# A change to a kernel

A Trainium2 kernel in Tile for eight cores. Each change is traced through the code before it is run; then its result is given, and at the end why.

## The inputs

From the reference program:

~~~python
kernel_name = 'mk_adj_preln_d1_adj_r2_a017d9'
_drawn_inputs = setup_float32
def setup_float32(seed: int=0):
    np.random.seed(seed)
    _w = jnp.asarray
    def _rec_inputs():
        import jax
        import jax.numpy as jnp
        _gk = jax.random.key(0)
        x = -0.0002928 + 1 * jax.random.normal(jax.random.fold_in(_gk, 1), (8192, 256), jnp.float32)
        _w = (1.0 + jnp.arange(8192, dtype=jnp.float32)) ** (-0.5)
        _w = _w / _w.mean()
        _pij = jnp.clip(0.000244141 * _w[:, None] * _w[None, :], 0.0, 1.0)
        _a = jax.random.uniform(jax.random.fold_in(_gk, 2), (8192, 8192)) < _pij
        _a = jnp.logical_or(_a, jnp.eye(8192, dtype=bool))
        _af = _a.astype(jnp.float32)
        _af = _af * jax.random.uniform(jax.random.fold_in(_gk, 3), (8192, 8192), jnp.float32, 0.05, 1)
        adj = _af
        return (x, adj)
    x, adj = _rec_inputs()
    def _L0_gnn_setup():
        import jax, jax.numpy as jnp
        import numpy as np
        EPS = 1e-08
        key = jax.random.key(0)
        k1, k2, k3, k4 = jax.random.split(key, 4)
        N, IN, OUT = (4096, 256, 256)
        x = jax.random.normal(k1, (N, IN), dtype=jnp.float32)
        adj = jax.random.uniform(k2, (N, N), dtype=jnp.float32)
        W = jax.random.normal(k3, (OUT, IN), dtype=jnp.float32) * (1.0 / np.sqrt(IN))
        b = jax.random.normal(k4, (OUT,), dtype=jnp.float32) * 0.01
        return {'x': x, 'adj': adj, 'W': W, 'b': b}
    _L0_gnn_all = _L0_gnn_setup()
    _L0_gnn_in = {k: v for k, v in _L0_gnn_all.items() if k in ('W', 'b')}
    del _L0_gnn_all
    return {'x': x, 'adj': adj, 'L0_gnn_W': _L0_gnn_in['W'], 'L0_gnn_b': _L0_gnn_in['b']}
def setup_float32(seed=0):
    import zlib
    import numpy as np
    out = dict(_drawn_inputs(seed))
    spreads = {}
    factors = {'L0_gnn_b': 7.393}
    for name, (base, spread) in spreads.items():
        noise = np.random.default_rng([zlib.crc32(name.encode()), seed]).standard_normal(out[name].shape)
        drawn = base * np.exp(spread * noise) if base else spread * noise
        out[name] = jnp.asarray(drawn.astype(out[name].dtype))
    for name, factor in factors.items():
        out[name] = (out[name] * factor).astype(out[name].dtype)
    return out
def setup_inputs():
    return {k: jnp.asarray(v).astype(jnp.bfloat16) for k, v in setup_float32(0).items()}
~~~

## The kernel

This version passes the check below.

~~~python
from concourse import mybir
import concourse.bass as bass
from concourse.masks import make_identity
BF = mybir.dt.bfloat16
F32 = mybir.dt.float32
AF = mybir.ActivationFunctionType
ALU = mybir.AluOpType
ENG = mybir.EngineType
D = 256
NK = 8
NU = 16
NSEND = 2 * NU + NK
GROUP = [list(range(8))]
def input_shard_spec():
    rows = (("core_a", "core_b", "hbm"), None)
    return {"adj": rows, "x": rows}
def plan():
    t_load = [5.7 + (u > 0) * 0.8 + 3.2 * u + 0.75 * max(0, u - 1) for u in range(NU)]
    t_deg = [t + 4.3 for t in t_load]
    t_z = [t + 3.5 for t in t_deg]
    t_tr = [t + 4.2 for t in t_load]
    todo = {m: list(range(NU)) for m in range(NK)}
    begun = set()
    items = [[] for _ in range(NU + 1)]
    t, nxt, c = 0.0, 0, 0.535
    while any(todo.values()):
        while nxt < NU and t_deg[nxt] <= t + 0.5 * c:
            t = max(t, t_deg[nxt]) + 0.2
            nxt += 1
        best = None
        for m in range(NK):
            if not todo[m] or t_tr[2 * m + 1] > t or (m % 2 and m - 1 not in begun):
                continue
            u = todo[m][0]
            if t_z[u] > t:
                continue
            left = len(todo[m]) if nxt < NU or t < t_z[NU - 1] else 1000 - m
            if best is None or left > best[0]:
                best = (left, m, u)
        if best is None:
            t += 0.1
            continue
        _, m, u = best
        todo[m].pop(0)
        begun.add(m)
        items[nxt].append((m, u))
        t += c
    return items
def kernel(tc, ins, outs):
    nc = tc.nc
    adj, x, W, bvec = ins["adj"], ins["x"], ins["L0_gnn_W"], ins["L0_gnn_b"]
    out = outs[0]
    obuf = nc.dram_tensor("obuf", [NK, 8, 128, D], BF)
    items = plan()
    with tc.sbuf_pool(name="res", bufs=1) as res, \
         tc.sbuf_pool(name="natp", bufs=3) as natp, \
         tc.sbuf_pool(name="junkp", bufs=1) as junkp, \
         tc.sbuf_pool(name="work", bufs=2) as work, \
         tc.psum_pool(name="accp", bufs=1) as accp, \
         tc.psum_pool(name="psp", bufs=1) as psp, \
         tc.manual_schedule(engines={ENG.PE, ENG.DVE, ENG.Activation, ENG.SP, ENG.Pool}):
        adjT = [res.tile([128, 32, 128], F32, name=f"adjT{k}") for k in range(NK)]
        adjB = [t[:].bitcast(BF).rearrange("p b (i t) -> p b i t", t=2) for t in adjT]
        zr = [res.tile([128, 2, 2, D], BF, name=f"zr{u}") for u in range(NU)]
        acc = [accp.tile([128, 2, D], F32, name=f"acc{m}") for m in range(4)]
        xh = [res.tile([128, 4, D], BF, name=f"x{h}") for h in range(2)]
        xs = [xh[k // 4][:, k % 4] for k in range(NK)]
        z0s = [res.tile([128, D], BF, name=f"z0_{k}") for k in range(NK)]
        dis = res.tile([128, NK], F32, name="dis")
        nats = []
        def load_unit(u):
            nat = natp.tile([128, 2, 2048], BF, name="nat")
            nats.append(nat)
            for a in range(4):
                nc.sync.dma_start(
                    out=nat[32 * a:32 * a + 32],
                    in_=adj[64 * u:64 * u + 64, 2048 * a:2048 * a + 2048].rearrange("(I i) j -> i I j", i=32))
        x_v = x[:, :].rearrange("(h k p) d -> h p k d", p=128, k=4)
        w_nat = res.tile([128, 2, D], BF, name="w_nat")
        b_bc = res.tile([128, D], BF, name="b_bc")
        nc.sync.dma_start(out=xh[0][:], in_=x_v[0])
        nc.scalar.dma_start(out=w_nat[:], in_=W[:, :].rearrange("(o p) d -> p o d", p=128))
        load_unit(0)
        nc.sync.dma_start(out=xh[1][:], in_=x_v[1])
        load_unit(1)
        load_unit(2)
        nc.sync.dma_start(out=b_bc[:], in_=bvec[:].unsqueeze(0).to_broadcast([128, D]))
        eps5 = res.tile([128, 1], F32, name="eps5")
        nc.vector.memset(eps5[:], 1e-5)
        eps8 = res.tile([128, 1], F32, name="eps8")
        nc.vector.memset(eps8[:], 1e-8)
        warm = res.tile([128, 1], F32, name="warm")
        nc.scalar.activation(warm[:], eps5[:], AF.Sqrt)
        ident = res.tile([128, 128], BF, name="ident")
        make_identity(nc, ident[:])
        m32 = res.tile([128, 32], F32, name="m32")
        nc.vector.tensor_reduce(m32[:], ident[:].rearrange("p (b i) -> p i b", b=4),
                                axis=mybir.AxisListType.X, op=ALU.add)
        wT = res.tile([128, 2, D], BF, name="wT")
        wps = psp.tile([128, 2, D], BF, name="tp")
        for ii in range(2):
            for o in range(2):
                nc.tensor.transpose(wps[:, ii, 128 * o:128 * o + 128], w_nat[:, o, 128 * ii:128 * ii + 128], ident[:])
        nc.scalar.copy(wT[:], wps[:])
        rstd = [res.tile([128, 4], F32, name=f"rstd{h}") for h in range(2)]
        mv = [res.tile([128, 4, 2], F32, name=f"mv{h}") for h in range(2)]
        def stats(h):
            st = work.tile([128, 4, 6], F32, name="st", bufs=1)
            for k in range(4):
                nc.vector.bn_stats(st[:, k], xh[h][:, k])
            for k in range(4):
                nc.vector.bn_aggr(mv[h][:, k], st[:, k])
            nc.scalar.activation(rstd[h][:], mv[h][:, :, 1], AF.Sqrt, bias=eps5[:], scale=1.0)
            nc.vector.reciprocal(rstd[h][:], rstd[h][:])
        ys, yTs, zps = {}, {}, {}
        def prep_y(k):
            ys[k] = work.tile([128, D], BF, name="y", bufs=4)
            nc.vector.tensor_scalar(ys[k][:], xs[k], mv[k // 4][:, k % 4, 0:1], 0.0, op0=ALU.subtract, op1=ALU.max)
        def prep_t(p):
            tp = psp.tile([128, 2, 2, 128], BF, name="tp")
            for j in range(2):
                for ii in range(2):
                    nc.tensor.transpose(tp[:, j, ii], ys[2 * p + j][:, 128 * ii:128 * ii + 128], ident[:])
            yTs[p] = work.tile([128, 2, 2, 128], BF, name="yT")
            nc.scalar.copy(yTs[p][:], tp[:])
        def prep_m(p):
            zps[p] = psp.tile([128, 2, D], F32, name="zp", bufs=2)
            for j in range(2):
                for ii in range(2):
                    nc.tensor.matmul(zps[p][:, j], lhsT=yTs[p][:, j, ii], rhs=wT[:, ii], start=ii == 0, stop=ii == 1)
        def prep_z(p):
            for j in range(2):
                k = 2 * p + j
                nc.scalar.activation(z0s[k][:], zps[p][:, j], AF.Copy, scale=rstd[k // 4][:, k % 4:k % 4 + 1])
        stats(0)
        for k in range(4):
            prep_y(k)
        prep_t(0)
        prep_t(1)
        prep_m(0)
        prep_m(1)
        prep_z(0)
        started = [False] * NK
        def unit_product(m, u):
            bank = acc[m // 2]
            for b in range(2):
                for t in range(2):
                    st_ = (m % 2 == 0) and not started[m]
                    started[m] = True
                    nc.tensor.matmul(bank[:, m % 2], lhsT=adjB[m][:, 2 * u + b, :, t], rhs=zr[u][:, b, t],
                                     start=st_, stop=u == NU - 1 and b == 1 and t == 1, skip_group_check=True)
        with tc.collective(replica_groups=GROUP, shared_outs=[z[:] for z in zr] + [obuf[:]], sems=NU + NK + 1) as cc:
            sems = cc.sems
            def finish(m):
                nc.gpsimd.tensor_tensor(out=xs[m], in0=xs[m], in1=b_bc[:], op=ALU.add)
                nc.vector.scalar_tensor_tensor(out=xs[m], in0=acc[m // 2][:, m % 2], scalar=dis[:, m:m + 1],
                                               in1=xs[m], op0=ALU.mult, op1=ALU.add)
                n = cc.remote_dma_broadcast_einops(obuf[m], xs[m], remote_sem=sems[NU + m], local_sem=sems[NU + NK],
                                                   repeat="R p f -> S R p f")
                cc.wait_inc(sems[NU + m], n, acquire=[obuf[m]])
                nc.sync.dma_start(
                    out=out[:, :].rearrange("(R m c p) d -> m c R p d", R=8, m=NK, c=16)[m],
                    in_=obuf[m].rearrange("R (c p) d -> c R p d", c=16))
            done = [0] * NK
            def products(lst):
                for m, u in lst:
                    unit_product(m, u)
                    done[m] += 1
                    if done[m] == NU:
                        finish(m)
            for u in range(NU):
                k, h = u // 2, u % 2
                nat = nats[u]
                pa = work.tile([128, 2], F32, name="pa")
                pd = work.tile([128, 1], F32, name="pd")
                ja = junkp.tile([128, 2048], mybir.dt.uint8, name="ja")
                nc.scalar.activation(ja[:], nat[:, 0], AF.Copy, accum_out=pa[:, 0:1])
                ja = junkp.tile([128, 2048], mybir.dt.uint8, name="ja")
                nc.scalar.activation(ja[:, 0:1024], nat[:, 1, 0:1024], AF.Copy, accum_out=pa[:, 1:2])
                jd = junkp.tile([128, 1024], BF, name="jd")
                nc.vector.tensor_scalar(jd[:], nat[:, 1, 1024:], 1.0, None, op0=ALU.mult, op1=ALU.add,
                                        accum_out=pd[:])
                for I in range(2):
                    src = nat[:, I].bitcast(F32).rearrange("p (h b q) -> p b h q", h=2, q=16)
                    nc.vector.transpose(adjT[k][:, :, 64 * h + 32 * I:64 * h + 32 * I + 32], src)
                if u + 3 < NU:
                    load_unit(u + 3)
                if u == 0:
                    stats(1)
                    for kk in range(4, NK):
                        prep_y(kk)
                products(items[u])
                if h == 0:
                    dp = psp.tile([128, 1], F32, name="dp")
                b0 = 64 * h
                nc.tensor.matmul(dp[b0:b0 + 32], lhsT=m32[:], rhs=pa[:, 0:1], start=True, stop=True)
                nc.tensor.matmul(dp[b0 + 32:b0 + 64], lhsT=m32[:], rhs=pa[:, 1:2], start=True, stop=False)
                nc.tensor.matmul(dp[b0 + 32:b0 + 64], lhsT=m32[:], rhs=pd[:], start=False, stop=True)
                sq = work.tile([128, 1], F32, name="sq")
                nc.scalar.activation(sq[b0:b0 + 64], dp[b0:b0 + 64], AF.Sqrt, bias=eps8[b0:b0 + 64], scale=1.0)
                nc.vector.reciprocal(dis[b0:b0 + 64, k:k + 1], sq[b0:b0 + 64])
                z = z0s[k]
                nc.vector.tensor_scalar(z[b0:b0 + 64], z0s[k][b0:b0 + 64], dis[b0:b0 + 64, k:k + 1], None,
                                        op0=ALU.mult)
                n = 0
                for t in range(2):
                    n += cc.remote_dma_broadcast_einops(
                        zr[u][:, :, t], z[b0 + t:b0 + 64:2], remote_sem=sems[u], local_sem=sems[NU + NK],
                        repeat="R (b q) f -> S (R q) b f", sizes=dict(q=16))
                cc.wait_inc(sems[u], n, acquire=[zr[u][:]])
                if u == 1:
                    prep_z(1)
                    prep_t(2)
                    prep_m(2)
                elif u == 2:
                    prep_t(3)
                    prep_m(3)
                elif u == 3:
                    prep_z(2)
                elif u == 4:
                    prep_z(3)
            products(items[NU])
            cc.wait_inc(sems[NU + NK], NSEND * nc.gpsimd.remote_dma_broadcast_local_sem_inc, block_collective=True)
~~~

## The check

Each version is built for the chip and then run in the instruction-level simulator with its race detector on. The run must end, and the outputs must be finite and agree with the reference within bounds. A version can fail by a data race, a semaphore race, a deadlock, NaN or inf, wrong values, a read of memory that it has not written, or a refusal by the build. The simulator fills memory that was never written with NaN and refuses most reads of bytes that still belong to an earlier tile. Tile gives a tile its slot at its first write; tiles of one tag take their slots in the order in which the code first writes them, while other ready work may be reordered; a deadlock over slots is found when the kernel is built. The race detector takes semaphore waits and drains, with what follows from them, as order. Queue order serves between TensorE's matmuls and transposes, except in the row-tile case below; on another engine it does not order a compute instruction's write after an earlier compute instruction's read, whatever the distance. It also counts as data races, when nothing orders them, two engines on one PSUM bank and 32-partition quadrant, reads included; two matmuls from different row tiles of one tiling mode into one bank and quadrant; and two Pool instructions in which different Q7 cores both read or both write the same 16 partitions, the cores being counted from each operand's start partition. A wait on an engine's compute instruction covers its earlier compute instructions. Most reads of SBUF or PSUM bytes last written under another tensor's name are refused, padding included.

## Change 1, to the kernel above

~~~diff
--- before.py
+++ after.py
@@ -1,6 +1,8 @@
 from concourse import mybir
 import concourse.bass as bass
 from concourse.masks import make_identity
+from concourse.libnrt import ArmIdentity, PhysicalAddress
+from concourse.replica_groups import get_dma_mask_from_physical
 BF = mybir.dt.bfloat16
 F32 = mybir.dt.float32
 AF = mybir.ActivationFunctionType
@@ -9,14 +11,14 @@
 D = 256
 NK = 8
 NU = 16
-NSEND = 2 * NU + NK
 GROUP = [list(range(8))]
+ARMS = 128
 def input_shard_spec():
     rows = (("core_a", "core_b", "hbm"), None)
     return {"adj": rows, "x": rows}
 def plan():
-    t_load = [5.7 + (u > 0) * 0.8 + 3.2 * u + 0.75 * max(0, u - 1) for u in range(NU)]
-    t_deg = [t + 4.3 for t in t_load]
+    t_load = [5.2 + (u > 0) * 0.4 + (u > 1) * 0.8 + 3.2 * u + 0.75 * max(0, u - 1) for u in range(NU)]
+    t_deg = [t + 4.5 for t in t_load]
     t_z = [t + 3.5 for t in t_deg]
     t_tr = [t + 4.2 for t in t_load]
     todo = {m: list(range(NU)) for m in range(NK)}
@@ -50,39 +52,40 @@
     nc = tc.nc
     adj, x, W, bvec = ins["adj"], ins["x"], ins["L0_gnn_W"], ins["L0_gnn_b"]
     out = outs[0]
-    obuf = nc.dram_tensor("obuf", [NK, 8, 128, D], BF)
     items = plan()
+    phys = {ArmIdentity(k, n=ARMS).logical: k for k in range(ARMS)}
     with tc.sbuf_pool(name="res", bufs=1) as res, \
-         tc.sbuf_pool(name="natp", bufs=3) as natp, \
          tc.sbuf_pool(name="junkp", bufs=1) as junkp, \
          tc.sbuf_pool(name="work", bufs=2) as work, \
          tc.psum_pool(name="accp", bufs=1) as accp, \
          tc.psum_pool(name="psp", bufs=1) as psp, \
          tc.manual_schedule(engines={ENG.PE, ENG.DVE, ENG.Activation, ENG.SP, ENG.Pool}):
+        prep_pool = tc.sbuf_pool(name="prep", bufs=1)
+        prep = prep_pool.__enter__()
         adjT = [res.tile([128, 32, 128], F32, name=f"adjT{k}") for k in range(NK)]
         adjB = [t[:].bitcast(BF).rearrange("p b (i t) -> p b i t", t=2) for t in adjT]
         zr = [res.tile([128, 2, 2, D], BF, name=f"zr{u}") for u in range(NU)]
+        natb = [res.tile([128, 2, 2048], BF, name=f"nat{i}") for i in range(3)]
         acc = [accp.tile([128, 2, D], F32, name=f"acc{m}") for m in range(4)]
-        xh = [res.tile([128, 4, D], BF, name=f"x{h}") for h in range(2)]
-        xs = [xh[k // 4][:, k % 4] for k in range(NK)]
+        xh = [res.tile([128, 2, D], BF, name=f"x{h}") for h in range(4)]
+        xs = [xh[k // 2][:, k % 2] for k in range(NK)]
         z0s = [res.tile([128, D], BF, name=f"z0_{k}") for k in range(NK)]
         dis = res.tile([128, NK], F32, name="dis")
-        nats = []
         def load_unit(u):
-            nat = natp.tile([128, 2, 2048], BF, name="nat")
-            nats.append(nat)
             for a in range(4):
                 nc.sync.dma_start(
-                    out=nat[32 * a:32 * a + 32],
+                    out=natb[u % 3][32 * a:32 * a + 32],
                     in_=adj[64 * u:64 * u + 64, 2048 * a:2048 * a + 2048].rearrange("(I i) j -> i I j", i=32))
-        x_v = x[:, :].rearrange("(h k p) d -> h p k d", p=128, k=4)
-        w_nat = res.tile([128, 2, D], BF, name="w_nat")
+        x_v = x[:, :].rearrange("(h k p) d -> h p k d", p=128, k=2)
+        w_nat = prep.tile([128, 2, D], BF, name="w_nat")
         b_bc = res.tile([128, D], BF, name="b_bc")
         nc.sync.dma_start(out=xh[0][:], in_=x_v[0])
         nc.scalar.dma_start(out=w_nat[:], in_=W[:, :].rearrange("(o p) d -> p o d", p=128))
         load_unit(0)
         nc.sync.dma_start(out=xh[1][:], in_=x_v[1])
         load_unit(1)
+        nc.sync.dma_start(out=xh[2][:], in_=x_v[2])
+        nc.sync.dma_start(out=xh[3][:], in_=x_v[3])
         load_unit(2)
         nc.sync.dma_start(out=b_bc[:], in_=bvec[:].unsqueeze(0).to_broadcast([128, D]))
         eps5 = res.tile([128, 1], F32, name="eps5")
@@ -91,55 +94,68 @@
         nc.vector.memset(eps8[:], 1e-8)
         warm = res.tile([128, 1], F32, name="warm")
         nc.scalar.activation(warm[:], eps5[:], AF.Sqrt)
-        ident = res.tile([128, 128], BF, name="ident")
+        ident = prep.tile([128, 128], BF, name="ident")
         make_identity(nc, ident[:])
         m32 = res.tile([128, 32], F32, name="m32")
         nc.vector.tensor_reduce(m32[:], ident[:].rearrange("p (b i) -> p i b", b=4),
                                 axis=mybir.AxisListType.X, op=ALU.add)
-        wT = res.tile([128, 2, D], BF, name="wT")
+        wT = prep.tile([128, 2, D], BF, name="wT")
         wps = psp.tile([128, 2, D], BF, name="tp")
         for ii in range(2):
             for o in range(2):
                 nc.tensor.transpose(wps[:, ii, 128 * o:128 * o + 128], w_nat[:, o, 128 * ii:128 * ii + 128], ident[:])
         nc.scalar.copy(wT[:], wps[:])
-        rstd = [res.tile([128, 4], F32, name=f"rstd{h}") for h in range(2)]
-        mv = [res.tile([128, 4, 2], F32, name=f"mv{h}") for h in range(2)]
-        def stats(h):
-            st = work.tile([128, 4, 6], F32, name="st", bufs=1)
-            for k in range(4):
-                nc.vector.bn_stats(st[:, k], xh[h][:, k])
-            for k in range(4):
-                nc.vector.bn_aggr(mv[h][:, k], st[:, k])
-            nc.scalar.activation(rstd[h][:], mv[h][:, :, 1], AF.Sqrt, bias=eps5[:], scale=1.0)
-            nc.vector.reciprocal(rstd[h][:], rstd[h][:])
+        rstd = [res.tile([128, 2], F32, name=f"rstd{p}") for p in range(4)]
+        mv = [res.tile([128, 2, 2], F32, name=f"mv{p}") for p in range(4)]
+        st = [res.tile([128, 2, 6], F32, name=f"st{p}") for p in range(4)]
         ys, yTs, zps = {}, {}, {}
-        def prep_y(k):
-            ys[k] = work.tile([128, D], BF, name="y", bufs=4)
-            nc.vector.tensor_scalar(ys[k][:], xs[k], mv[k // 4][:, k % 4, 0:1], 0.0, op0=ALU.subtract, op1=ALU.max)
+        def prep_s(p):
+            for j in range(2):
+                nc.vector.bn_stats(st[p][:, j], xh[p][:, j])
+        def prep_r(p):
+            for j in range(2):
+                nc.vector.bn_aggr(mv[p][:, j], st[p][:, j])
+            nc.scalar.activation(rstd[p][:], mv[p][:, :, 1], AF.Sqrt, bias=eps5[:], scale=1.0)
+            nc.vector.reciprocal(rstd[p][:], rstd[p][:])
+        def prep_y(p):
+            for j in range(2):
+                k = 2 * p + j
+                ys[k] = prep.tile([128, D], BF, name="y", bufs=2)
+                nc.vector.tensor_scalar(ys[k][:], xs[k], mv[p][:, j, 0:1], 0.0, op0=ALU.subtract, op1=ALU.max)
         def prep_t(p):
             tp = psp.tile([128, 2, 2, 128], BF, name="tp")
             for j in range(2):
                 for ii in range(2):
                     nc.tensor.transpose(tp[:, j, ii], ys[2 * p + j][:, 128 * ii:128 * ii + 128], ident[:])
-            yTs[p] = work.tile([128, 2, 2, 128], BF, name="yT")
+            yTs[p] = prep.tile([128, 2, 2, 128], BF, name="yT")
             nc.scalar.copy(yTs[p][:], tp[:])
         def prep_m(p):
             zps[p] = psp.tile([128, 2, D], F32, name="zp", bufs=2)
             for j in range(2):
                 for ii in range(2):
                     nc.tensor.matmul(zps[p][:, j], lhsT=yTs[p][:, j, ii], rhs=wT[:, ii], start=ii == 0, stop=ii == 1)
-        def prep_z(p):
-            for j in range(2):
-                k = 2 * p + j
-                nc.scalar.activation(z0s[k][:], zps[p][:, j], AF.Copy, scale=rstd[k // 4][:, k % 4:k % 4 + 1])
-        stats(0)
-        for k in range(4):
-            prep_y(k)
+        def prep_z(k):
+            nc.scalar.activation(z0s[k][:], zps[k // 2][:, k % 2], AF.Copy, scale=rstd[k // 2][:, k % 2:k % 2 + 1])
+        prep_s(0)
+        prep_r(0)
+        prep_y(0)
         prep_t(0)
-        prep_t(1)
         prep_m(0)
-        prep_m(1)
         prep_z(0)
+        fill = {
+            0: [lambda: prep_s(1)],
+            1: [lambda: prep_z(1), lambda: prep_r(1), lambda: prep_y(1)],
+            2: [lambda: prep_t(1)],
+            3: [lambda: prep_m(1), lambda: prep_z(2), lambda: prep_s(2)],
+            4: [lambda: prep_r(2), lambda: prep_y(2)],
+            5: [lambda: prep_z(3), lambda: prep_t(2)],
+            6: [lambda: prep_m(2), lambda: prep_s(3)],
+            7: [lambda: prep_z(4), lambda: prep_r(3), lambda: prep_y(3)],
+            8: [lambda: prep_t(3)],
+            9: [lambda: prep_m(3), lambda: prep_z(5)],
+            10: [lambda: prep_z(6)],
+            11: [lambda: prep_z(7)],
+        }
         started = [False] * NK
         def unit_product(m, u):
             bank = acc[m // 2]
@@ -149,28 +165,11 @@
                     started[m] = True
                     nc.tensor.matmul(bank[:, m % 2], lhsT=adjB[m][:, 2 * u + b, :, t], rhs=zr[u][:, b, t],
                                      start=st_, stop=u == NU - 1 and b == 1 and t == 1, skip_group_check=True)
-        with tc.collective(replica_groups=GROUP, shared_outs=[z[:] for z in zr] + [obuf[:]], sems=NU + NK + 1) as cc:
+        with tc.collective(replica_groups=GROUP, shared_outs=[z[:] for z in zr], sems=NU + 1) as cc:
             sems = cc.sems
-            def finish(m):
-                nc.gpsimd.tensor_tensor(out=xs[m], in0=xs[m], in1=b_bc[:], op=ALU.add)
-                nc.vector.scalar_tensor_tensor(out=xs[m], in0=acc[m // 2][:, m % 2], scalar=dis[:, m:m + 1],
-                                               in1=xs[m], op0=ALU.mult, op1=ALU.add)
-                n = cc.remote_dma_broadcast_einops(obuf[m], xs[m], remote_sem=sems[NU + m], local_sem=sems[NU + NK],
-                                                   repeat="R p f -> S R p f")
-                cc.wait_inc(sems[NU + m], n, acquire=[obuf[m]])
-                nc.sync.dma_start(
-                    out=out[:, :].rearrange("(R m c p) d -> m c R p d", R=8, m=NK, c=16)[m],
-                    in_=obuf[m].rearrange("R (c p) d -> c R p d", c=16))
-            done = [0] * NK
-            def products(lst):
-                for m, u in lst:
-                    unit_product(m, u)
-                    done[m] += 1
-                    if done[m] == NU:
-                        finish(m)
             for u in range(NU):
                 k, h = u // 2, u % 2
-                nat = nats[u]
+                nat = natb[u % 3]
                 pa = work.tile([128, 2], F32, name="pa")
                 pd = work.tile([128, 1], F32, name="pd")
                 ja = junkp.tile([128, 2048], mybir.dt.uint8, name="ja")
@@ -185,11 +184,12 @@
                     nc.vector.transpose(adjT[k][:, :, 64 * h + 32 * I:64 * h + 32 * I + 32], src)
                 if u + 3 < NU:
                     load_unit(u + 3)
-                if u == 0:
-                    stats(1)
-                    for kk in range(4, NK):
-                        prep_y(kk)
-                products(items[u])
+                for m, v in items[u]:
+                    unit_product(m, v)
+                for f in fill.get(u, []):
+                    f()
+                if u == 12:
+                    prep_pool.__exit__(None, None, None)
                 if h == 0:
                     dp = psp.tile([128, 1], F32, name="dp")
                 b0 = 64 * h
@@ -205,19 +205,49 @@
                 n = 0
                 for t in range(2):
                     n += cc.remote_dma_broadcast_einops(
-                        zr[u][:, :, t], z[b0 + t:b0 + 64:2], remote_sem=sems[u], local_sem=sems[NU + NK],
+                        zr[u][:, :, t], z[b0 + t:b0 + 64:2], remote_sem=sems[u], local_sem=sems[NU],
                         repeat="R (b q) f -> S (R q) b f", sizes=dict(q=16))
                 cc.wait_inc(sems[u], n, acquire=[zr[u][:]])
-                if u == 1:
-                    prep_z(1)
-                    prep_t(2)
-                    prep_m(2)
-                elif u == 2:
-                    prep_t(3)
-                    prep_m(3)
-                elif u == 3:
-                    prep_z(2)
-                elif u == 4:
-                    prep_z(3)
-            products(items[NU])
-            cc.wait_inc(sems[NU + NK], NSEND * nc.gpsimd.remote_dma_broadcast_local_sem_inc, block_collective=True)
+            cc.wait_inc(sems[NU], 2 * NU * nc.gpsimd.remote_dma_broadcast_local_sem_inc, block_collective=True)
+        for m in range(NK):
+            nc.vector.tensor_tensor(out=xs[m], in0=xs[m], in1=b_bc[:], op=ALU.add)
+        with tc.sbuf_pool(name="recvp", bufs=1) as recvp:
+            extra = [recvp.tile([128, 7, D], BF, name=f"extra{i}") for i in range(2)]
+            recv = [natb[m // 2][:, m % 2, 0:7 * D].rearrange("p (r f) -> p r f", r=7) for m in range(6)] \
+                + [e[:] for e in extra]
+            with tc.collective(replica_groups=GROUP, shared_outs=[n[:] for n in natb] + [e[:] for e in extra],
+                               sems=NK + 1) as cc:
+                sems = cc.sems
+                done = [0] * NK
+                for lst in items[:NU]:
+                    for m, v in lst:
+                        done[m] += 1
+                order = []
+                for m, v in items[NU]:
+                    unit_product(m, v)
+                    done[m] += 1
+                    if done[m] == NU:
+                        order.append(m)
+                        nc.vector.scalar_tensor_tensor(out=xs[m], in0=acc[m // 2][:, m % 2], scalar=dis[:, m:m + 1],
+                                                       in1=xs[m], op0=ALU.mult, op1=ALU.add)
+                for arm in tc.SwitchCoreId([ENG.Pool], n=ARMS):
+                    rank = arm.logical % 8
+                    dst = phys[arm.logical - rank]
+                    pa_ = ArmIdentity(dst, n=ARMS).pa
+                    if rank:
+                        for m in order:
+                            mask = get_dma_mask_from_physical(int(arm), dst)
+                            cc.remote_dma(recv[m][:, rank - 1], xs[m], remote_sem=sems[m], local_sem=sems[NK],
+                                          pid=pa_.pnc, routing_id=pa_.rid, dma_engine_mask=mask)
+                        cc.wait_inc(sems[NK], NK * bin(mask).count("1"), block_collective=True)
+                    else:
+                        n = 0
+                        for r in range(1, 8):
+                            n += bin(get_dma_mask_from_physical(phys[arm.logical + r], int(arm))).count("1")
+                        cc.wait_entry_barrier(synchronizes=[recv[order[0]]])
+                        for m in order:
+                            cc.wait_inc(sems[m], n, acquire=[recv[m]])
+                out_v = out[:, :].rearrange("(r m p) d -> m p r d", r=8, m=NK)
+                for m in order:
+                    nc.sync.dma_start(out=out_v[m, :, 0], in_=xs[m])
+                    nc.sync.dma_start(out=out_v[m, :, 1:8], in_=recv[m])
~~~

### Trace

1. Hunks in order.
 - Imports: `ArmIdentity`, `PhysicalAddress`, `get_dma_mask_from_physical`. `NSEND` goes and `ARMS = 128` comes.
 - `plan()`: new load and degree constants.
 - `obuf` goes. The `natp` pool becomes three `res` tiles `natb`. A pool `prep` is entered by hand.
 - `xh` becomes four tiles of two blocks. `w_nat`, `ident`, `wT`, `y` (2 slots) and `yT` (1 slot) move to `prep`.
 - `rstd`, `mv`, `st` become one tile per pair. Preparation is spread by `fill`, and `prep` closes at u == 12.
 - `finish` goes. The bias add moves from Pool to DVE.
 - The first collective shares only `zr`, with NU + 1 semaphores.
 - A second collective shares `natb` and two `extra` tiles. Ranks 1–7 send `xs[m]` to rank 0, and every core then stores `xs` and `recv` to `out`.

2. Does the new plan place a product before its operands? An (m, v) pair needs `t_z[v] <= t`, later than `t_deg[v]`, so v < nxt, and unit v's broadcast is already issued. It also needs `t_tr[2m+1] <= t`. Load times differ by at most about 4.75 and t_deg − t_tr is 0.3. For m = 0, t_tr[1] = 5.2 + 0.4 + 3.2 + 4.2 = 13.0, and t_deg[0] = 9.7, so nxt ≥ 1. `items[1]` follows the transposes of unit 1 in the loop body. For m = 7, t_deg[14] precedes t_tr[15], so nxt ≥ 15, and unit 15's transposes also come before `items[15]`. This holds.

3. Does every m finish in `items[NU]`? Product (m, 15) needs t_z[15], by which time nxt = 16. So all eight land in `items[16]`, and `order` has eight entries. `bank[:, m % 2]` still opens with the even m through `m - 1 not in begun`, so only the even group clears the bank's bits. The odd one finds them clear and overwrites, as the Trainium skill's PSUM page allows for disjoint columns.

4. Does `fill` supply z0 in time? Unit u reads `z0s[u//2]`.
 - z0[0] is made before the loop; z0[1] at u=1, needed at 2; z0[2] at 3, needed at 4; z0[3] at 5, needed at 6.
 - z0[4] at 7, needed at 8; z0[5] at 9, needed at 10; z0[6] at 10, needed at 12; z0[7] at 11, needed at 14.
 - Statistics: `prep_s(1)` at 0 precedes `prep_r(1)` at 1; s(2) at 3, r(2) at 4; s(3) at 6, r(3) at 7.

5. Can the smaller pools deadlock? `y` has two slots, and `prep_y(1)` at u=1 follows `prep_t(0)`; y(2) at 4 follows t(1) at 2; y(3) at 7 follows t(2) at 5. `yT` has one slot: t(1) at 2 follows m(0); t(2) at 5 follows m(1) at 3; t(3) at 8 follows m(2) at 6. `zp` has two slots: m(2) at 6 follows z(1) at 1, and m(3) at 9 follows z(3) at 5. Each reuse comes after its last reader in the text.

6. Is anything in `prep` used after u == 12? Last uses are `prep_t(3)` at 8 for `ident` and `y`, and `prep_m(3)` at 9 for `yT` and `wT`. `prep_z` reads `zps` and `rstd`, not in `prep`. `m32` is in `res`. The close is late enough, and it is the last opened SBUF pool.

7. Does SBUF hold it? Bytes per partition, small tiles taken as 32-byte multiples: adjT 131072, zr 32768, natb 24576, xh 4096, z0 4096, b_bc 512, m32 128, dis and three constants 128, rstd 128, mv 128, st 256: 197888. junkp 4096 gives 201984, and work 192 gives 202176. With prep (1024 + 256 + 1024 + 1024 + 1024 = 4352) it is 206528. After the close, recvp takes 2 × 3584 = 7168: 209344. The usable figure is about 208 KiB, 212992. It fits.

8. Is `natb` reuse ordered? `load_unit(u + 3)` writes `natb[u % 3]` after both `ja` reads, `jd` and the transposes of unit u are issued, and Tile tracks those reads. In the second collective `recv[0..5]` are slices of `natb`, 7 × 256 = 1792 of 2048 columns, declared in `shared_outs`. Rank 0, which sends nothing, calls `wait_entry_barrier`. Whether a sender's first `remote_dma` waits by itself is not printed.

9. Are the counts consistent? A sender issues eight copies with one `mask`, and waits for `NK * bin(mask).count("1")` on the local semaphore. Rank 0 sums the mask bits of ranks 1–7 for each `sems[m]`. Both count one per engine. The step per engine is in `remote_dma`, which is not printed. Each `sems[m]` serves only one block, and only the full total is awaited.

10. Is the arithmetic of the tail right on rank 0? `xs[m]` gets the bias on DVE after all `prep_y` reads. `out_v` takes row r·1024 + m·128 + p, which is the shard of rank r. `recv[m][:, rank - 1]` goes to r = 1..7. Rank 0's output is complete. The DVE operands are SBUF bf16, or one PSUM input with an SBUF one, starting at partition 0, so they are legal.

11. Who writes `recv` on ranks 1–7? The only writer is `cc.remote_dma(recv[m][:, rank - 1], ...)`, whose target is `dst = phys[arm.logical - rank]`, the rank-0 core. No copy lands on ranks 1–7. Yet the final loop is outside `SwitchCoreId`: `nc.sync.dma_start(out=out_v[m, :, 1:8], in_=recv[m])` runs on every core. For m = 0..5 those cores read `natb`, which holds adjacency rows: written, under the same name, but not results.

12. And m = 6, 7 on ranks 1–7? `recv[6]` and `recv[7]` are `extra0` and `extra1`, and no instruction of that core or of a peer writes them there. If they take the place of `prep`, its 4352 bytes hold `w_nat`, `ident`, `wT`, `y` and `yT`, so `extra0` reads bytes last written under those names, and the rest of `extra1` reaches bytes that nothing wrote. The check refuses either. The old code had no such case: `obuf[m]` was filled on all eight cores by the broadcast. The `acquire=[recv[m]]` on rank 0 satisfies the build's tracking, but is not executed on the other ranks.

13. Could that read be harmless? Only if the simulator leaves ranks 1–7 aside, or treats a shared output as written. Neither shows in the printed lines. `SwitchCoreId` gives different programs per rank, so ranks other than 0 must run for rank 0 to receive.

14. Weighing: planning, slots, space, PSUM and rank-0 values close. The unwritten `extra` tiles on seven cores do not; the fault occurs on every schedule, and it precedes any comparison of those cores' outputs. The forecast is a refused read of `extra0` or `extra1` on a non-zero rank. The doubt is whether only rank 0's result and reads count.

Verdict before the run: it reads memory that it has not written, or goes out of bounds (chance of passing: 36 in 100).

### Result

The version read memory that it had not written, or went out of bounds.

~~~text
concourse.bass_interp.WorkerFailure: Worker process crashed during simulation: 4 (exit code 1), 5 (exit code 1), 7 (exit code 1)
Worker 4 raised RuntimeError: Attempt to read data for sbuf tensor extra0_1002 (id: 174) accessed memory that's potentially conflicting with
- w_nat_158 (line 80, id: 46)
- ident_184 (line 97, id: 51)
- wT_191 (line 102, id: 53)
- y_552 (line 123, 
~~~

## Why change 1 failed

Another version passed the same check. Against the failing version:

~~~diff
--- before.py
+++ after.py
@@ -53,6 +53,7 @@
     adj, x, W, bvec = ins["adj"], ins["x"], ins["L0_gnn_W"], ins["L0_gnn_b"]
     out = outs[0]
     items = plan()
+    pid = nc.sync.partition_id()
     phys = {ArmIdentity(k, n=ARMS).logical: k for k in range(ARMS)}
     with tc.sbuf_pool(name="res", bufs=1) as res, \
          tc.sbuf_pool(name="junkp", bufs=1) as junkp, \
@@ -190,6 +191,11 @@
                     f()
                 if u == 12:
                     prep_pool.__exit__(None, None, None)
+                    recv_pool = tc.sbuf_pool(name="recvp", bufs=1)
+                    recvp = recv_pool.__enter__()
+                    extra = [recvp.tile([128, 7, D], BF, name=f"extra{i}") for i in range(2)]
+                    for e in extra:
+                        nc.gpsimd.memset(e[:], 0.0)
                 if h == 0:
                     dp = psp.tile([128, 1], F32, name="dp")
                 b0 = 64 * h
@@ -211,43 +217,43 @@
             cc.wait_inc(sems[NU], 2 * NU * nc.gpsimd.remote_dma_broadcast_local_sem_inc, block_collective=True)
         for m in range(NK):
             nc.vector.tensor_tensor(out=xs[m], in0=xs[m], in1=b_bc[:], op=ALU.add)
-        with tc.sbuf_pool(name="recvp", bufs=1) as recvp:
-            extra = [recvp.tile([128, 7, D], BF, name=f"extra{i}") for i in range(2)]
-            recv = [natb[m // 2][:, m % 2, 0:7 * D].rearrange("p (r f) -> p r f", r=7) for m in range(6)] \
-                + [e[:] for e in extra]
-            with tc.collective(replica_groups=GROUP, shared_outs=[n[:] for n in natb] + [e[:] for e in extra],
-                               sems=NK + 1) as cc:
-                sems = cc.sems
-                done = [0] * NK
-                for lst in items[:NU]:
-                    for m, v in lst:
-                        done[m] += 1
-                order = []
-                for m, v in items[NU]:
-                    unit_product(m, v)
+        recv = [natb[m // 2][:, m % 2, 0:7 * D].rearrange("p (r f) -> p r f", r=7) for m in range(6)] \
+            + [e[:] for e in extra]
+        with tc.collective(replica_groups=GROUP, shared_outs=[n[:] for n in natb] + [e[:] for e in extra],
+                           sems=NK + 1) as cc:
+            sems = cc.sems
+            done = [0] * NK
+            for lst in items[:NU]:
+                for m, v in lst:
                     done[m] += 1
-                    if done[m] == NU:
-                        order.append(m)
-                        nc.vector.scalar_tensor_tensor(out=xs[m], in0=acc[m // 2][:, m % 2], scalar=dis[:, m:m + 1],
-                                                       in1=xs[m], op0=ALU.mult, op1=ALU.add)
-                for arm in tc.SwitchCoreId([ENG.Pool], n=ARMS):
-                    rank = arm.logical % 8
-                    dst = phys[arm.logical - rank]
-                    pa_ = ArmIdentity(dst, n=ARMS).pa
-                    if rank:
-                        for m in order:
-                            mask = get_dma_mask_from_physical(int(arm), dst)
-                            cc.remote_dma(recv[m][:, rank - 1], xs[m], remote_sem=sems[m], local_sem=sems[NK],
-                                          pid=pa_.pnc, routing_id=pa_.rid, dma_engine_mask=mask)
-                        cc.wait_inc(sems[NK], NK * bin(mask).count("1"), block_collective=True)
-                    else:
-                        n = 0
-                        for r in range(1, 8):
-                            n += bin(get_dma_mask_from_physical(phys[arm.logical + r], int(arm))).count("1")
-                        cc.wait_entry_barrier(synchronizes=[recv[order[0]]])
-                        for m in order:
-                            cc.wait_inc(sems[m], n, acquire=[recv[m]])
-                out_v = out[:, :].rearrange("(r m p) d -> m p r d", r=8, m=NK)
+            order = []
+            for m, v in items[NU]:
+                unit_product(m, v)
+                done[m] += 1
+                if done[m] == NU:
+                    order.append(m)
+                    nc.vector.scalar_tensor_tensor(out=xs[m], in0=acc[m // 2][:, m % 2], scalar=dis[:, m:m + 1],
+                                                   in1=xs[m], op0=ALU.mult, op1=ALU.add)
+            for arm in tc.SwitchCoreId([ENG.Pool], n=ARMS):
+                rank = arm.logical % 8
+                dst = phys[arm.logical - rank]
+                pa_ = ArmIdentity(dst, n=ARMS).pa
+                if rank:
+                    for m in order:
+                        mask = get_dma_mask_from_physical(int(arm), dst)
+                        cc.remote_dma(recv[m][:, rank - 1], xs[m], remote_sem=sems[m], local_sem=sems[NK],
+                                      pid=pa_.pnc, routing_id=pa_.rid, dma_engine_mask=mask)
+                    cc.wait_inc(sems[NK], NK * bin(mask).count("1"), block_collective=True)
+                else:
+                    n = 0
+                    for r in range(1, 8):
+                        n += bin(get_dma_mask_from_physical(phys[arm.logical + r], int(arm))).count("1")
+                    cc.wait_entry_barrier(synchronizes=[recv[order[0]]])
+                    for m in order:
+                        cc.wait_inc(sems[m], n, acquire=[recv[m]])
+            out_v = out[:, :].rearrange("(r m p) d -> m p r d", r=8, m=NK)
+            with tc.If(pid == 0):
                 for m in order:
                     nc.sync.dma_start(out=out_v[m, :, 0], in_=xs[m])
                     nc.sync.dma_start(out=out_v[m, :, 1:8], in_=recv[m])
+        recv_pool.__exit__(None, None, None)
~~~

The closing loop runs on all eight cores, because it stands after the `SwitchCoreId` arms: `nc.sync.dma_start(out=out_v[m, :, 1:8], in_=recv[m])`. But `recv` is filled on rank 0 only, since each sender aims at `dst = phys[arm.logical - rank]`. A dependent after the join waits for the largest count that any arm announced, and the join pads the other arms up to it, so ranks 1–7 do not hang there. They go on to read `recv[6]` and `recv[7]`, which are `extra0` and `extra1`, tiles that nothing wrote on those cores.

`extra0` has 3584 bytes per partition. The message, as far as it is printed, names `w_nat`, `ident`, `wT` and `y` under it, tiles of the closed `prep` pool. The check's rule decides: most reads of SBUF or PSUM bytes last written under another tensor's name are refused, this store's read of `extra0` among them.

`with tc.If(pid == 0):` cures it by confining both stores to core 0. The passing version also writes both `extra` tiles with memsets on every core. Either change removes the refused read on ranks 1–7, and the run does not separate them. The memsets by themselves would leave the stores in place: zeros would be stored on the other cores, and `natb`'s adjacency rows as well. In the first kernel the broadcast filled `obuf[m]` on every core.

On a chip, ranks 1–7 would store stale bytes as results. Whether that harms depends on whether their `out` is shared or used, which is not printed. Not run.

The trace in hindsight. The forecast was right. Steps 11 and 12 decided it: copies land on rank 0 alone, yet every core stores `recv`. None of the steps that carry the forecast proves false, but for step 12's remark on `acquire`. The sum in step 7 recounts to 209344, and `prep` to 4352.

Step 12's placement of `extra` over `prep` was a condition; the message settles it for `extra0`. Its remark that `acquire` "satisfies the build's tracking" was a guess. Its next words, that it "is not executed on the other ranks", are false as a contrast: `cc.wait_inc` executes nothing on rank 0 either, and the reads after the join wait on ranks 1–7 too, where the join has padded the count. What those ranks lack is the data. Steps 8 and 9 rested on unprinted code of `remote_dma`. Step 13's doubt is settled: workers 4, 5 and 7 crashed, so reads on other ranks count.

The second fault, adjacency rows stored by ranks 1–7, is absent from the passing version because `tc.If(pid == 0)` guards those stores.

To carry over. When a broadcast to all cores becomes a gather to one, check every later read of the receive buffer, core by core, for a writer on that core, especially reads placed after the per-core arms.
